# A change to a kernel

A Trainium2 kernel in raw Bass. Each change is traced through the code before it is run; then its result is given, and at the end why.

## The inputs

From the reference program:

~~~python
kernel_name = 'mk_conv_preact_d2_conv_nchw128_68fb1d'
~~~

The reference program's inputs, by name, type and shape:

~~~text
x: float32 [4, 128, 128, 128]
L0_conv_ln_w: float32 [128]
L0_conv_ln_b: float32 [128]
L0_conv_W_in: float32 [512, 128]
L0_conv_conv_w: float32 [256, 4]
L0_conv_conv_b: float32 [256]
L0_conv_W_xproj: float32 [40, 256]
L0_conv_W_dt: float32 [256, 8]
L0_conv_b_dt: float32 [256]
L0_conv_A_log: float32 [256, 16]
L0_conv_D: float32 [256]
L0_conv_W_out: float32 [128, 256]
L1_conv_weight: float32 [128, 1152]
L1_conv_offset_w: float32 [18, 128, 3, 3]
L1_conv_mask_w: float32 [9, 128, 3, 3]
~~~

## The kernel

This version passes the check below. Parts that the changes do not touch are left out, as marked.

~~~python
from contextlib import ExitStack
import numpy as np
import concourse.bass as bass
from concourse import mybir
F32 = mybir.dt.float32
I32 = mybir.dt.int32
U32 = mybir.dt.uint32
ALU = mybir.AluOpType
ACT = mybir.ActivationFunctionType
P = 128
NB, C, H, W = 4, 128, 128, 128
L = H * W
DI, NH = 256, 2
NS, R = 16, 8
KC = 4
XR = R + 2 * NS
T = 512
NJ = L // T
ROWS = T // W
GN = 4
NG = NS // GN
EPS = 1e-5
KK = 9
NO = 3 * KK
TW = W + 3
LO, HI = -2.0, 128.0
def wait(eng, sem, value):
    if not isinstance(value, int) or value > 0:
        eng.wait_ge(sem, value)
def build(nc, A, out):
    x_img = A["x"].rearrange("b c h w -> b c (h w)")
    out_img = out.rearrange("b c h w -> b c (h w)")
    x1_dram = nc.dram_tensor("x1_dram", (NB, C, L), F32).ap()
    bc_dram = nc.dram_tensor("bc_dram", (NB, 2, NS, T), F32).ap()
    g_dram = nc.dram_tensor("g_dram", (NB, C, (H + 2) * W), F32).ap()
    table = nc.dram_tensor("table", (NB * TW * TW, 4 * C), F32).ap()
    with ExitStack() as keep:
        def kept(name, shape, dt=F32):
            return keep.enter_context(nc.sbuf_tensor(name, shape, dt))
        K = {
            "ident": kept("ident", [P, P]),
            "group_mean": kept("group_mean", [P, P]),
            "eps": kept("eps", [P, 1]),
            "affine1": kept("affine1", [P, 2, NB]),
            "affine2": kept("affine2", [P, 2, NB]),
            "stats2": kept("stats2", [P, NB, NJ * 6]),
        }
        with ExitStack() as layer0:
            def held(name, shape, dt=F32):
                return layer0.enter_context(nc.sbuf_tensor(name, shape, dt))
            M = {
                "center": held("center", [P, P]),
                "center_b": held("center_b", [P, NB, P]),
                "shift_b": held("shift_b", [P, NB]),
                "mean_all": held("mean_all", [P, P]),
# ... lines 56 to 66 stand in the diff
            mamba_block(nc, x_img, x1_dram, bc_dram, K, M)
        gn2_block(nc, K, g_dram, table)
        table_block(nc, K, x1_dram, g_dram, table)
        deform_block(nc, A, K, x1_dram, g_dram, table, out_img)
class Names:
    def __init__(self, nc, ctx):
        self.nc, self.ctx = nc, ctx
    def sem(self, name):
        return self.ctx.enter_context(self.nc.semaphore(name))
    def sb(self, name, shape, dt=F32):
        return self.ctx.enter_context(self.nc.sbuf_tensor(name, shape, dt))
    def ps(self, name, shape):
        return self.ctx.enter_context(self.nc.psum_tensor(name, shape, F32))
def affine_pe(pe, K, mv, psum, mv_ready, spread_ready, mean_out, var_out):
    pe.wait_ge(mv_ready, 1)
    pe.matmul(psum[:, 0:NB], K["group_mean"][:, :], mv[:, :, 0], start=True, stop=True).then_inc(mean_out, 1)
    pe.wait_ge(spread_ready, 1)
    pe.matmul(psum[:, NB:2 * NB], K["group_mean"][:, :], mv[:, :, 1], start=True, stop=True).then_inc(var_out, 1)
def affine_dve(dve, link, mv, psum, tmp, affine, mv_ready, spread_ready, mean_out, root_ready):
    dve.wait_ge(mean_out, 1)
    link(dve.tensor_copy(tmp[:, 0, :], psum[:, 0:NB]))
    link(dve.tensor_tensor(tmp[:, 1, :], mv[:, :, 0], tmp[:, 0, :], ALU.subtract))
    link(dve.tensor_tensor(tmp[:, 1, :], tmp[:, 1, :], tmp[:, 1, :], ALU.mult))
    dve.tensor_tensor(mv[:, :, 1], mv[:, :, 1], tmp[:, 1, :], ALU.add).then_inc(spread_ready, 1)
    dve.wait_ge(root_ready, 1)
    link(dve.reciprocal(affine[:, 0, :], tmp[:, 2, :]))
    link(dve.tensor_tensor(tmp[:, 1, :], tmp[:, 0, :], affine[:, 0, :], ALU.mult))
    link(dve.tensor_scalar(affine[:, 1, :], tmp[:, 1, :], -1.0, None, ALU.mult))
def gn1_block(nc, A, x_img, K, M):
    XT = 4 * T
    with ExitStack() as ctx:
        n = Names(nc, ctx)
        xin = n.sb("gn1_x", [P, NB, XT])
        stats = n.sb("gn1_stats", [P, NB, NJ * 6])
        mv = n.sb("gn1_mv", [P, NB, 2])
        tmp = n.sb("gn1_tmp", [P, 3, NB])
        a_log = n.sb("a_log", [P, NH, NS])
# ... lines 104 to 110 stand in the diff
        loaded = [n.sem(f"gn1_loaded{b}") for b in range(NB)]
        weights = n.sem("weights_loaded")
        stats_done = n.sem("gn1_stats_done")
        mv_ready, spread_ready = n.sem("gn1_mv_ready"), n.sem("gn1_spread_ready")
        mean_out, var_out, root_ready = n.sem("gn1_mean_out"), n.sem("gn1_var_out"), n.sem("gn1_root")
        affine_ready, bias_out, shift_out = n.sem("gn1_affine"), n.sem("bias_out"), n.sem("shift_out")
        exp_ready, chain = n.sem("a_exp_ready"), n.sem("gn1_chain")
        block = ctx.enter_context(nc.Block())
        loads = [(K["ident"][:, :], A["ident"]), (K["group_mean"][:, :], A["group_mean"]),
                 (M["center"][:, :], A["center"]), (M["mean_all"][:, :], A["mean_all"]),
                 (w_raw[:, :], A["w_in"]), (M["w_x"][:, :, :], A["w_x"].rearrange("(h p) m -> p h m", p=P)),
                 (M["w_dt"][:, :], A["w_dt"]), (M["w_out"][:, :, :], A["w_out"].rearrange("(h p) m -> p h m", p=P)),
                 (M["vecs"][:, :, 0:1], A["conv_b"].rearrange("(h p o) -> p h o", p=P, o=1)),
                 (M["vecs"][:, :, 1:2], A["b_dt"].rearrange("(h p o) -> p h o", p=P, o=1)),
                 (a_log[:, :, :], A["a_log"].rearrange("(h p) m -> p h m", p=P)),
# ... lines 126 to 132 stand in the diff
            for b in range(NB):
                sp.dma_start(xin[:, b, :], x_img[b, :, 0:XT]).then_inc(loaded[b], 16)
            with sp.Fori(1, NL) as j:
                for b in range(NB):
                    sp.wait_ge(stats_done, j * NB + (b + 1 - NB))
                    sp.dma_start(xin[:, b, :], x_img[b, :, bass.ds(j * XT, XT)]).then_inc(loaded[b], 16)
        @block.scalar
        def _(act):
            with nc.allow_non_contiguous_dma(reason="vectors, once"):
                for dst, src in loads:
                    act.dma_start(dst, src).then_inc(weights, 16)
            act.wait_ge(weights, 16 * len(loads))
            nc.scalar.activation(M["a_neg"][:, :, :], a_log[:, :, :], ACT.Exp).then_inc(exp_ready, 1)
            act.wait_ge(var_out, 1)
            nc.scalar.activation(tmp[:, 2, :], psum[:, NB:2 * NB], ACT.Sqrt, bias=K["eps"][:, :]).then_inc(root_ready, 1)
        @block.tensor
        def _(pe):
            pe.wait_ge(weights, 16 * len(loads))
            affine_pe(pe, K, mv, psum, mv_ready, spread_ready, mean_out, var_out)
            for m in range(4):
                last = pe.matmul(bias_psum[:, m:m + 1], w_raw[:, m * P:(m + 1) * P], ln_wb[:, 1:2],
                                 start=True, stop=True)
            last.then_inc(bias_out, 1)
            pe.wait_ge(affine_ready, 1)
            pe.matmul(shift_psum[:, 0:NB], M["center"][:, :], K["affine1"][:, 1, :], start=True, stop=True)\
                .then_inc(shift_out, 1)
        @block.vector
        def _(dve):
            count = [0]
            def link(ins):
                count[0] += 1
                ins.then_inc(chain, 1)
                dve.wait_ge(chain, count[0])
            link(dve.memset(K["eps"][:, :], EPS))
            def chunk(j):
                for b in range(NB):
                    dve.wait_ge(loaded[b], j * 16 + 16)
                    for q in range(XT // T):
                        at = (j * (XT // T) + q) * 6
                        where = slice(at, at + 6) if isinstance(at, int) else bass.ds(at, 6)
                        last = dve.bn_stats(stats[:, b, where], xin[:, b, q * T:(q + 1) * T])
                    last.then_inc(stats_done, 1)
            for j in range(NL):
                chunk(j)
            dve.wait_ge(stats_done, NL * NB)
            for b in range(NB):
                last = dve.bn_aggr(mv[:, b, :], stats[:, b, :])
            link(last)
            dve.wait_ge(weights, 16 * len(loads))
            dve.sem_inc(mv_ready, 1)
            affine_dve(dve, link, mv, psum, tmp, K["affine1"], mv_ready, spread_ready, mean_out, root_ready)
            dve.sem_inc(affine_ready, 1)
            for b in range(NB):
                dve.tensor_scalar(M["center_b"][:, b, :], M["center"][:, :], K["affine1"][:, 0, b:b + 1], None, ALU.mult)
            dve.tensor_scalar(M["w_in"][:, :], w_raw[:, :], ln_wb[:, 0:1], None, ALU.mult)
# ... lines 188 to 194 stand in the diff
            dve.tensor_copy(M["bias_in"][:, :], bias_psum[:, 0:4])
            dve.wait_ge(shift_out, 1)
            link(dve.tensor_copy(M["shift_b"][:, :], shift_psum[:, 0:NB]))
def mamba_block(nc, x_img, x1_dram, bc_dram, K, M):
    RA, RD, RH, RP = 2, 2, 4, 4
    FS = 11
    with ExitStack() as ctx:
# ... lines 202 to 213 stand in the diff
        soft = n.sb("soft_tail", [P, NH, T])
        relu = n.sb("soft_relu", [P, NH, T])
        Bb = n.sb("B_rows", [P, NS, T])
        Cb = n.sb("C_rows", [P, NS, T])
        dbu = n.sb("dBu", [P, RD, NH, T])
        hs = n.sb("states", [P, RH, NH, T])
        pr = n.sb("states_C", [P, RP, NH, T])
        carry = n.sb("carry", [P, NB, NS, NH])
        yg = n.sb("y_gated", [P, NH, T])
        dA = n.ps("dA", [P, RA, NH, T])
        y = n.ps("y", [P, NH, T])
        front = n.ps("front", [P, 2, T])
        x_loaded = [n.sem(f"x_loaded{b}") for b in range(NB)]
        x1_stored = [n.sem(f"x1_stored{b}") for b in range(NB)]
        bc_stored = n.sem("bc_stored")
        b_landed = [n.sem(f"b_landed{g}") for g in range(NG)]
        c_landed = [n.sem(f"c_landed{g}") for g in range(NG)]
        init_done = n.sem("init_done")
        pe_front = n.sem("pe_front")
        act_front = n.sem("act_front")
        rstd_ready = n.sem("rstd_ready")
        xn_ready = n.sem("xn_ready")
        soft_ready = n.sem("soft_ready")
        delta_ready = n.sem("delta_ready")
        du_ready = n.sem("du_ready")
        dA_ready = n.sem("dA_ready")
        dbu_made = n.sem("dbu_made")
        scanned = n.sem("scanned")
# ... lines 242 to 247 stand in the diff
        x1_counted = n.sem("x1_counted")
        soft_steps = n.sem("soft_steps")
        sp_pause = n.sem("sp_pause")
        dve_pause = n.sem("dve_pause")
        block = ctx.enter_context(nc.Block())
        def px(j):
            return slice(j * T, (j + 1) * T) if isinstance(j, int) else bass.ds(j * T, T)
        def later(j, b, k):
            return (j + (b + k) // NB, (b + k) % NB) if (b + k) // NB else (j, b + k)
        def schedule(eng, prologue, iteration):
            prologue()
            with eng.Fori(0, NJ - 1) as j:
                iteration(j, False)
            iteration(NJ - 1, True)
        @block.sync
        def _(sp):
            def load_x(j, b):
                sp.dma_start(xt[:, b, :], x_img[b, :, px(j)]).then_inc(x_loaded[b], 16)
            def move_bc(j, b):
                U = j * NB + b
                sp.wait_ge(act_front, U * FS + 10)
                sp.dma_start(bc_dram[b].rearrange("s n t -> (s n) t"), xdbl[R:XR, :]).then_inc(bc_stored, 16)
                sp.wait_ge(bc_stored, U * 16 + 16)
                sp.sem_inc(sp_pause, 1)
                for g in range(NG):
                    for s, dst, sem, made in ((0, Bb, b_landed, dbu_made), (1, Cb, c_landed, p_made)):
                        sp.wait_ge(made, U * NS + GN * (g + 1))
                        rows = bc_dram[b, s, g * GN:(g + 1) * GN, :]
                        sp.dma_start(dst[:, g * GN:(g + 1) * GN, :],
                                     rows.unsqueeze(0).to_broadcast([P, GN, T])).then_inc(sem[g], 16)
            def after_tail(j, b, last):
                U = j * NB + b
                sp.wait_ge(x1_added, U + 3)
                sp.dma_start(x1_dram[b, :, px(j)], xt[:, b, :]).then_inc(x1_stored[b], 16)
                if not last:
                    sp.wait_ge(x1_counted, U + 1)
                    sp.wait_ge(x1_stored[b], j * 16 + 16)
                    load_x(j + 1, b)
            def prologue():
                for b in range(NB):
                    load_x(0, b)
                move_bc(0, 0)
            def iteration(j, last):
                for b in range(NB):
                    if b > 0:
                        after_tail(j, b - 1, last)
                    if not (last and b == NB - 1):
                        move_bc(*later(j, b, 1))
                after_tail(j, NB - 1, last)
                if last:
                    for b in range(NB):
                        sp.wait_ge(x1_stored[b], 16 * NJ)
            schedule(sp, prologue, iteration)
        @block.scalar
        def _(act):
            def part_a(j, b, stage):
                V = j * NB + b
                if stage == 0:
                    act.wait_ge(pe_front, V * FS + 1)
                    nc.scalar.activation(sq[:, :], front[:, 0, :], ACT.Square, bias=M["shift_b"][:, b:b + 1])\
# ... lines 308 to 346 stand in the diff
                    nc.scalar.activation(soft[:, :, :], soft[:, :, :], ACT.Ln, bias=1.0).then_inc(soft_ready, 1)
            def keep(j, b, m):
                idx = (j * NB + b) * NS + m
                act.wait_ge(scanned, idx + 3)
                nc.scalar.activation(carry[:, b, m, :], hs[:, m % RH, :, T - 1], ACT.Copy).then_inc(h_kept, 1)
            def step(j, b, m):
                idx = (j * NB + b) * NS + m
                if m == 0:
                    act.wait_ge(delta_ready, j * NB + b + 1)
                act.wait_ge(scanned, idx + 1)
                for h in range(NH):
                    last = nc.scalar.activation(dA[:, m % RA, h, :], delta[:, b % 2, h, :], ACT.Exp,
                                                scale=M["a_neg"][:, h, m:m + 1])
                last.then_inc(dA_ready, 1)
            def prologue():
# ... lines 362 to 374 stand in the diff
                        if m >= 2:
                            keep(j, b, m - 2)
# ... lines 377 to 386 stand in the diff
        @block.gpsimd
        def _(pool):
            def step(j, b, m):
                U = j * NB + b
                if m == 0:
                    pool.wait_ge(du_ready, U + 1)
                if m % GN == 0:
                    pool.wait_ge(b_landed[m // GN], U * 16 + 16)
# ... lines 395 to 406 stand in the diff
            def stage(j, b, k):
                V, s = j * NB + b, b % 2
                if k == 0:
                    pe.wait_ge(x_loaded[b], j * 16 + 16)
                    pe.wait_ge(act_front, V * FS + 1)
                    last = pe.matmul(front[:, 0, :], M["center_b"][:, b, :], xt[:, b, :], start=True, stop=True)
                elif k == 1:
                    pe.wait_ge(act_front, V * FS + 2)
                    last = pe.matmul(front[:, 1, :], M["mean_all"][:, :], sq[:, :], start=True, stop=True)
                elif k in (2, 3, 4, 5):
                    if k == 2:
# ... lines 418 to 430 stand in the diff
                elif k == 8:
                    pe.wait_ge(act_front, V * FS + 9)
                    for h in range(NH):
                        last = pe.matmul(front[0:XR, 0, :], M["w_x"][:, h, :], u[:, s, h, :],
                                         start=h == 0, stop=h == NH - 1)
                else:
                    h = k - 9
                    pe.wait_ge(act_front, V * FS + 10)
                    last = pe.matmul(front[:, k % 2, :], M["w_dt"][:, h * P:(h + 1) * P], xdbl[0:R, :],
                                     start=True, stop=True)
                last.then_inc(pe_front, 1)
            def tail(j, b, bank_free):
                U = j * NB + b
                pe.wait_ge(gated, U + 2)
                pe.wait_ge(*bank_free)
# ... lines 446 to 486 stand in the diff
            def norm(j, b):
                V = j * NB + b
                dve.wait_ge(rstd_ready, V + 1)
                dve.scalar_tensor_tensor(out=xn[:, :], in0=front[:, 0, :], scalar=M["shift_b"][:, b:b + 1],
                                         in1=rstd[:, :], op0=ALU.add, op1=ALU.mult).then_inc(xn_ready, 1)
            def deltas(j, b):
# ... lines 493 to 500 stand in the diff
                dve.wait_ge(dbu_made, idx + NS + 1)
                dve.wait_ge(h_kept, idx + 1)
                for h in range(NH):
                    last = dve.tensor_tensor_scan(hs[:, m % RH, h, :], dA[:, m % RA, h, :], dbu[:, m % RD, h, :],
                                                  carry[:, b, m, h:h + 1], ALU.mult, ALU.add)
                last.then_inc(scanned, 1)
            def times_c(j, b, m):
                U = j * NB + b
                if m % GN == 0:
                    dve.wait_ge(c_landed[m // GN], U * 16 + 16)
                dve.wait_ge(scanned, U * NS + m + 3)
                dve.wait_ge(p_used, U * NS + m + 1)
                dve.tensor_tensor(pr[:, m % RP, :, :], hs[:, m % RH, :, :], Cb[:, m:m + 1, :].to_broadcast([P, NH, T]),
                                  ALU.mult).then_inc(p_made, 1)
# ... lines 515 to 521 stand in the diff
                dve.tensor_tensor(xt[:, b, :], xt[:, b, :], front[:, 1, :], ALU.add).then_inc(x1_added, 1)
                dve.wait_ge(x1_added, U + 3)
                dve.sem_inc(dve_pause, 1)
                where = slice(j * 6, j * 6 + 6) if isinstance(j, int) else bass.ds(j * 6, 6)
                dve.bn_stats(K["stats2"][:, b, where], xt[:, b, :]).then_inc(x1_counted, 1)
            def prologue():
                dve.sem_inc(scanned, 2)
                dve.sem_inc(p_made, NS)
                dve.sem_inc(p_used, RP)
                dve.sem_inc(gated, 1)
                dve.sem_inc(x1_added, 2)
                dve.memset(carry[:, :, :, :], 0.0).then_inc(init_done, 1)
                dve.memset(xin[:, :, :, 0:KC - 1], 0.0).then_inc(init_done, 1)
                dve.wait_ge(init_done, 2)
                norm(0, 0)
                deltas(0, 0)
                norm(0, 1)
            def iteration(j, last):
                for b in range(NB):
                    for m in range(NS):
# ... lines 542 to 554 stand in the diff
                add_x(j, NB - 1)
            schedule(dve, prologue, iteration)
def gn2_block(nc, K, g_dram, table):
    FZ = 2 * TW * 4 * C // P
    with ExitStack() as ctx:
        n = Names(nc, ctx)
        mv = n.sb("gn2_mv", [P, NB, 2])
        tmp = n.sb("gn2_tmp", [P, 3, NB])
        zeros = n.sb("zeros", [P, FZ])
        psum = n.ps("gn2_psum", [P, T])
        zero_ready, zeroed = n.sem("zero_ready"), n.sem("zeroed")
        mv_ready, spread_ready = n.sem("gn2_mv_ready"), n.sem("gn2_spread_ready")
        mean_out, var_out, root_ready = n.sem("gn2_mean_out"), n.sem("gn2_var_out"), n.sem("gn2_root")
        chain = n.sem("gn2_chain")
        block = ctx.enter_context(nc.Block())
        rows = table.rearrange("(b y x) c -> b y (x c)", b=NB, y=TW)
        @block.sync
        def _(sp):
            sp.wait_ge(zero_ready, 1)
            count = 0
            for b in range(NB):
                for y in (0, TW - 2):
                    flat = rows[b, y:y + 2, :].rearrange("y (q f) -> (y q) f", q=P // 2)
                    sp.dma_start(flat, zeros[:, :]).then_inc(zeroed, 16)
                    count += 16
                for y in (0, H + 1):
                    sp.dma_start(g_dram[b, :, y * W:(y + 1) * W], zeros[:, 0:W]).then_inc(zeroed, 16)
                    count += 16
            sp.wait_ge(zeroed, count)
            for b in range(NB):
                for x in (0, TW - 2):
                    sp.dma_start(rows[b, 1:P + 1, x * 4 * C:(x + 2) * 4 * C], zeros[:, 0:8 * C]).then_inc(zeroed, 16)
                    count += 16
            sp.wait_ge(zeroed, count)
        @block.scalar
        def _(act):
            act.wait_ge(var_out, 1)
            nc.scalar.activation(tmp[:, 2, :], psum[:, NB:2 * NB], ACT.Sqrt, bias=K["eps"][:, :]).then_inc(root_ready, 1)
        @block.tensor
        def _(pe):
            affine_pe(pe, K, mv, psum, mv_ready, spread_ready, mean_out, var_out)
        @block.vector
        def _(dve):
            count = [0]
            def link(ins):
                count[0] += 1
                ins.then_inc(chain, 1)
                dve.wait_ge(chain, count[0])
            dve.memset(zeros[:, :], 0.0).then_inc(zero_ready, 1)
            for b in range(NB):
                last = dve.bn_aggr(mv[:, b, :], K["stats2"][:, b, :])
            last.then_inc(mv_ready, 1)
            affine_dve(dve, link, mv, psum, tmp, K["affine2"], mv_ready, spread_ready, mean_out, root_ready)
def table_block(nc, K, x1_dram, g_dram, table):
    with ExitStack() as ctx:
        n = Names(nc, ctx)
        xa = n.sb("x1_in", [P, 2, T])
        ga = n.sb("g_chan", [P, 2, T])
        gt = n.sb("g_pix", [P, 2, ROWS, C])
        tp = n.ps("g_turned", [P, 2, ROWS, C])
        loaded = [n.sem(f"x1_loaded{s}") for s in range(2)]
        g_stored = [n.sem(f"g_stored{s}") for s in range(2)]
        t_stored = [n.sem(f"t_stored{s}") for s in range(2)]
        g_ready, turned, copied = n.sem("g_ready"), n.sem("turned"), n.sem("copied")
        block = ctx.enter_context(nc.Block())
        spots = table.rearrange("(b y x) c -> b x y c", b=NB, y=TW)
        def schedule(eng, iteration):
            iteration(0)
            with eng.Fori(1, NJ) as j:
                iteration(j)
        def span(start, size):
            return slice(start, start + size) if isinstance(start, int) else bass.ds(start, size)
        @block.sync
        def _(sp):
            def iteration(j):
                for b in range(NB):
                    V, s = j * NB + b, b % 2
                    wait(sp, g_ready, V - 1)
                    sp.dma_start(xa[:, s, :], x1_dram[b, :, span(j * T, T)]).then_inc(loaded[s], 16)
                    sp.wait_ge(g_ready, V + 1)
# ... lines 635 to 639 left out
        def _(act):
            def iteration(j):
                for b in range(NB):
# ... lines 643 to 647 left out
                    nc.scalar.activation(ga[:, s, :], xa[:, s, :], ACT.Identity, bias=K["affine2"][:, 1, b:b + 1],
                                         scale=K["affine2"][:, 0, b:b + 1]).then_inc(g_ready, 1)
            schedule(act, iteration)
        @block.tensor
        def _(pe):
            def iteration(j):
                for b in range(NB):
# ... lines 655 to 657 left out
                    for r in range(ROWS):
                        last = pe.transpose(tp[:, s, r, :], ga[:, s, r * W:(r + 1) * W], K["ident"][:, :])
# ... lines 660 to 685 left out
def deform_block(nc, A, K, x1_dram, g_dram, table, out_img):
    RG, RS, RV, RT = 4, 2, 2, 2
    with ExitStack() as ctx:
# ... lines 689 to 727 left out
        def later(j, b, k):
            return (j + (b + k) // NB, (b + k) % NB) if (b + k) // NB else (j, b + k)
# ... lines 730 to 739 left out
        def _(sp):
# ... lines 741 to 752 left out
            def prologue():
                sp.dma_start(w_off[:, :, :], A["w_off"]).then_inc(weights, 16)
                sp.dma_start(w_tap[:, :, :], A["w_tap"]).then_inc(weights, 16)
                sp.dma_start(base[:, :, :], A["base"]).then_inc(weights, 16)
# ... lines 757 to 760 left out
            def iteration(j, first, last):
                for b in range(NB):
                    if not (first and b == 0):
                        store(*before(j, b))
                        if not (last and b == NB - 1):
                            load_x(*later(j, b, 1))
                    if not (last and b >= NB - 2):
                        sp.wait_ge(off_out, j * NB + b + 1)
                        sp.sem_inc(sp_pause, 1)
                        load_slab(*later(j, b, 2))
# ... lines 771 to 791 left out
        def _(act):
# ... lines 793 to 800 left out
            def iteration(j, first, last):
                for b in range(NB):
                    for k in range(KK):
# ... lines 804 to 808 left out
                        if k == 3 and not (last and b == NB - 1):
                            masks(*later(j, b, 1))
            schedule(act, prologue, iteration, lambda: None)
        @block.tensor
        def _(pe):
# ... lines 814 to 822 left out
            def turn(j, b, k):
# ... lines 824 to 826 left out
                for r in range(ROWS):
                    for q in range(2):
                        last = pe.matmul(vp[:, (b * KK + k) % RV, r * W:(r + 1) * W],
                                         S[:, (b * KK + k) % RS, r, q * C:(q + 1) * C], K["ident"][:, :],
# ... lines 831 to 843 left out
            def iteration(j, first, last):
                for b in range(NB):
                    for k in range(KK):
# ... lines 847 to 849 left out
                        if k == 1 and not (last and b == NB - 1):
                            offsets(*later(j, b, 1))
# ... lines 852 to 854 left out
        def _(dve):
            def positions(j, b):
# ... lines 857 to 864 left out
                link(dve.tensor_tensor(pos[:, :, :], raw, base[:, :, :], ALU.add))
# ... lines 866 to 871 left out
                link(dve.scalar_tensor_tensor(out=flat[:, :, :], in0=cell[:, :, 0:KK], scalar=float(TW),
                                              in1=cell[:, :, KK:2 * KK], op0=ALU.mult, op1=ALU.add))
                link(dve.tensor_scalar(index[:, s, :, :].rearrange("p k r -> p r k"), flat[:, :, :],
                                       float(b * TW * TW + 2 * TW + 2), None, ALU.add))
                link(dve.tensor_scalar(rest[:, :, :], frac[:, :, :], -1.0, 1.0, ALU.mult, ALU.add))
                link(dve.tensor_tensor(wy[:, 0, :, :], rest[:, :, 0:KK], mask[:, :, :], ALU.mult))
                link(dve.tensor_tensor(wy[:, 1, :, :], frac[:, :, 0:KK], mask[:, :, :], ALU.mult))
                dve.sem_inc(pos_ready, 1)
                for q in range(4):
                    side = (rest, frac)[q % 2][:, :, KK:2 * KK]
                    last = dve.tensor_tensor(wts[:, s, :, :, q].rearrange("p k r -> p r k"), wy[:, q // 2, :, :], side,
                                             ALU.mult)
                link(last)
                if b == NB - 1:
                    link(dve.tensor_scalar(base[:, :, 0:KK], base[:, :, 0:KK], float(ROWS), None, ALU.add))
# ... lines 887 to 890 left out
            def weigh(j, b, k):
# ... lines 892 to 896 left out
                dve.tensor_tensor(g, g, w, ALU.mult).then_inc(weighted, 1)
            def pair(j, b, k):
# ... lines 899 to 902 left out
                dve.tensor_tensor(S[:, (b * KK + k) % RS, :, :], g[:, :, 0:2 * C], g[:, :, 2 * C:4 * C], ALU.add)\
                    .then_inc(added, 1)
            def finish(j, b):
# ... lines 906 to 908 left out
                dve.tensor_tensor(xr[:, s, :], xr[:, s, :], acc[:, s, :], ALU.add).then_inc(finished, 1)
# ... lines 910 to 915 left out
            def iteration(j, first, last):
                for b in range(NB):
                    for k in range(KK):
# ... lines 919 to 923 left out
                        if k == 4 and not (last and b == NB - 1):
                            positions(*later(j, b, 1))
# ... lines 926 to 929 left out
def kernel(**inputs):
# ... lines 931 to 942 left out
    arrays = {
        "x": f["x"],
        "ident": eye,
# ... lines 946 to 952 left out
        "a_log": f["L0_conv_A_log"], "skip": f["L0_conv_D"], "w_out": f["L0_conv_W_out"].T,
# ... lines 954 to 962 left out
~~~

## The check

Each version is built for the chip and then run in the instruction-level simulator with its race detector on. The run must end, and the outputs must be finite and agree with the reference within bounds. A version can fail by a data race, a semaphore race, a deadlock, NaN or inf, wrong values, a read of memory that it has not written, or a refusal by the build. The simulator fills memory that was never written with NaN and refuses most reads of bytes that still belong to an earlier tile. The race detector takes semaphore waits and drains, with what follows from them, as order. Queue order serves between TensorE's matmuls and transposes, except in the row-tile case below; on another engine it does not order a compute instruction's write after an earlier compute instruction's read, whatever the distance. It also counts as data races, when nothing orders them, two engines on one PSUM bank and 32-partition quadrant, reads included; two matmuls from different row tiles of one tiling mode into one bank and quadrant; and two Pool instructions in which different Q7 cores both read or both write the same 16 partitions, the cores being counted from each operand's start partition. A wait on an engine's compute instruction covers its earlier compute instructions. Most reads of SBUF or PSUM bytes last written under another tensor's name are refused, padding included.

## Change 1, to the kernel above

~~~diff
--- before.py
+++ after.py
@@ -56,11 +56,10 @@
                 "w_in": held("w_in", [P, 2 * DI]),
                 "bias_in": held("bias_in", [P, 4]),
                 "conv_diag": held("conv_diag", [P, NH, KC, P]),
-                "skip_diag": held("skip_diag", [P, NH, P]),
                 "w_x": held("w_x", [P, NH, XR]),
                 "w_dt": held("w_dt", [R, DI]),
                 "w_out": held("w_out", [P, NH, C]),
-                "vecs": held("vecs", [P, NH, 2]),
+                "vecs": held("vecs", [P, NH, 3]),
                 "a_neg": held("a_neg", [P, NH, NS]),
             }
             gn1_block(nc, A, x_img, K, M)
@@ -104,7 +103,6 @@
         ln_wb = n.sb("ln_wb", [P, 2])
         w_raw = n.sb("w_raw", [P, 2 * DI])
         taps = n.sb("conv_taps", [P, NH, KC])
-        skip = n.sb("skip", [P, NH])
         psum = n.ps("gn1_psum", [P, T])
         bias_psum = n.ps("bias_psum", [P, T])
         shift_psum = n.ps("shift_psum", [P, T])
@@ -126,7 +124,7 @@
                  (ln_wb[:, 0:1], A["ln_w"].rearrange("(p o) -> p o", o=1)),
                  (ln_wb[:, 1:2], A["ln_b"].rearrange("(p o) -> p o", o=1)),
                  (taps[:, :, :], A["conv_w"].rearrange("(h p) k -> p h k", p=P)),
-                 (skip[:, :], A["skip"].rearrange("(h p) -> p h", p=P))]
+                 (M["vecs"][:, :, 2:3], A["skip"].rearrange("(h p o) -> p h o", p=P, o=1))]
         NL = L // XT
         @block.sync
         def _(sp):
@@ -188,7 +186,6 @@
             for h in range(NH):
                 for k in range(KC):
                     dve.tensor_scalar(M["conv_diag"][:, h, k, :], K["ident"][:, :], taps[:, h, k:k + 1], None, ALU.mult)
-                dve.tensor_scalar(M["skip_diag"][:, h, :], K["ident"][:, :], skip[:, h:h + 1], None, ALU.mult)
             dve.wait_ge(exp_ready, 1)
             dve.tensor_scalar(M["a_neg"][:, :, :], M["a_neg"][:, :, :], -1.0, None, ALU.mult)
             dve.wait_ge(bias_out, 1)
@@ -202,12 +199,11 @@
         n = Names(nc, ctx)
         xt = n.sb("x_tile", [P, NB, T])
         sq = n.sb("squares", [P, T])
-        lnv = n.sb("ln_var", [P, T])
         rstd = n.sb("rstd", [P, T])
         xn = n.sb("x_norm", [P, T])
         xin = n.sb("x_inner", [P, NB, NH, KC - 1 + T])
         u = n.sb("u", [P, 2, NH, T])
-        sz = n.sb("gate", [P, 2, NH, T])
+        sz = n.sb("gate", [P, NB, NH, T])
         delta = n.sb("delta", [P, 2, NH, T])
         du = n.sb("delta_u", [P, 2, NH, T])
         xdbl = n.sb("x_dbl", [XR, T])
@@ -242,6 +238,7 @@
         h_kept = n.sem("h_kept")
         p_made = n.sem("p_made")
         p_used = n.sem("p_used")
+        skipped = n.sem("skipped")
         gated = n.sem("gated")
         wo_out = n.sem("wo_out")
         x1_added = n.sem("x1_added")
@@ -308,39 +305,41 @@
                         .then_inc(act_front, 1)
                 elif stage == 1:
                     act.wait_ge(pe_front, V * FS + 2)
-                    nc.scalar.activation(lnv[:, :], front[:, 1, :], ACT.Ln, bias=K["eps"][:, :]).then_inc(act_front, 1)
+                    nc.scalar.activation(rstd[:, :], front[:, 1, :], ACT.Ln, bias=K["eps"][:, :]).then_inc(act_front, 1)
                     act.wait_ge(act_front, V * FS + 3)
-                    nc.scalar.activation(rstd[:, :], lnv[:, :], ACT.Exp, scale=-0.5).then_inc(rstd_ready, 1)
+                    nc.scalar.activation(rstd[:, :], rstd[:, :], ACT.Exp, scale=-0.5).then_inc(rstd_ready, 1)
+                elif stage in (2, 3):
+                    h = stage - 2
+                    act.wait_ge(pe_front, V * FS + 3 + h)
+                    nc.scalar.activation(xin[:, b, h, KC - 1:], front[:, h, :], ACT.Identity,
+                                         bias=M["bias_in"][:, h:h + 1]).then_inc(act_front, 1)
                 else:
-                    for h in range(NH):
-                        act.wait_ge(pe_front, V * FS + 3 + h)
-                        nc.scalar.activation(xin[:, b, h, KC - 1:], front[:, h, :], ACT.Identity,
-                                             bias=M["bias_in"][:, h:h + 1]).then_inc(act_front, 1)
+                    h = stage - 4
+                    act.wait_ge(pe_front, V * FS + 5 + h)
+                    nc.scalar.activation(sz[:, b, h, :], front[:, h, :], ACT.Identity,
+                                         bias=M["bias_in"][:, 2 + h:3 + h]).then_inc(act_front, 1)
             def part_b(j, b, stage):
                 V, s = j * NB + b, b % 2
                 if stage == 0:
-                    for h in range(NH):
-                        act.wait_ge(pe_front, V * FS + 5 + h)
-                        nc.scalar.activation(sz[:, s, h, :], front[:, h, :], ACT.Identity,
-                                             bias=M["bias_in"][:, 2 + h:3 + h]).then_inc(act_front, 1)
-                elif stage == 1:
                     act.wait_ge(act_front, V * FS + 7)
-                    nc.scalar.activation(sz[:, s, :, :], sz[:, s, :, :], ACT.Silu)
+                    nc.scalar.activation(sz[:, b, :, :], sz[:, b, :, :], ACT.Silu)
                     for h in range(NH):
                         act.wait_ge(pe_front, V * FS + 7 + h)
                         nc.scalar.activation(u[:, s, h, :], front[:, h, :], ACT.Silu,
                                              bias=M["vecs"][:, h, 0:1]).then_inc(act_front, 1)
+                    nc.scalar.preload_act_table_set("natural_log_exp_and_others")
                     nc.scalar.activation(xin[:, b, :, 0:KC - 1], xin[:, b, :, T:], ACT.Copy)
-                elif stage == 2:
+                elif stage == 1:
                     act.wait_ge(pe_front, V * FS + 9)
                     nc.scalar.activation(xdbl[:, :], front[0:XR, 0, :], ACT.Copy).then_inc(act_front, 1)
+                elif stage in (2, 3):
+                    h = stage - 2
+                    act.wait_ge(pe_front, V * FS + 10 + h)
+                    nc.scalar.activation(soft[:, h, :], front[:, 1 - h, :], ACT.Abs, bias=M["vecs"][:, h, 1:2])\
+                        .then_inc(soft_steps, 1)
+                    nc.scalar.activation(relu[:, h, :], front[:, 1 - h, :], ACT.Relu, bias=M["vecs"][:, h, 1:2])\
+                        .then_inc(act_front, 1)
                 else:
-                    for h in range(NH):
-                        act.wait_ge(pe_front, V * FS + 10 + h)
-                        nc.scalar.activation(soft[:, h, :], front[:, 1 - h, :], ACT.Abs, bias=M["vecs"][:, h, 1:2])\
-                            .then_inc(soft_steps, 1)
-                        nc.scalar.activation(relu[:, h, :], front[:, 1 - h, :], ACT.Relu, bias=M["vecs"][:, h, 1:2])\
-                            .then_inc(act_front, 1)
                     act.wait_ge(soft_steps, V * 3 + 2)
                     nc.scalar.activation(soft[:, :, :], soft[:, :, :], ACT.Exp, scale=-1.0).then_inc(soft_steps, 1)
                     act.wait_ge(soft_steps, V * 3 + 3)
@@ -362,13 +361,16 @@
                 act.sem_inc(act_front, 1)
                 act.sem_inc(h_kept, RH)
                 act.wait_ge(init_done, 2)
-                for stage in range(3):
+                nc.scalar.preload_act_table_set("natural_log_exp_and_others")
+                for stage in range(6):
                     part_a(0, 0, stage)
-                for stage in range(4):
+                for stage in range(5):
                     part_b(0, 0, stage)
-                for stage in range(3):
+                for stage in range(2):
                     part_a(0, 1, stage)
-            B_AT, A_AT = {5: 0, 8: 1, 9: 2, 11: 3}, {12: 0, 13: 1, 15: 2}
+            B_AT = {7: (0,), 10: (1,), 11: (2,), 12: (3, 4)}
+            A_AT = {13: (0,), 15: (1,)}
+            LATE_AT = {0: (2, 3), 1: (4, 5)}
             def iteration(j, last):
                 for b in range(NB):
                     for m in range(NS):
@@ -377,10 +379,14 @@
                         elif b > 0:
                             keep(j, b - 1, NS - 2 + m)
                         step(j, b, m)
-                        if m in B_AT and not (last and b == NB - 1):
-                            part_b(*later(j, b, 1), B_AT[m])
-                        if m in A_AT and not (last and b >= NB - 2):
-                            part_a(*later(j, b, 2), A_AT[m])
+                        if not (last and b == NB - 1):
+                            for stage in LATE_AT.get(m, ()):
+                                part_a(*later(j, b, 1), stage)
+                            for stage in B_AT.get(m, ()):
+                                part_b(*later(j, b, 1), stage)
+                        if not (last and b >= NB - 2):
+                            for stage in A_AT.get(m, ()):
+                                part_a(*later(j, b, 2), stage)
                 for m in range(NS - 2, NS):
                     keep(j, NB - 1, m)
             schedule(act, prologue, iteration)
@@ -395,12 +401,19 @@
                 pool.wait_ge(scanned, U * NS + m + 1)
                 nc.gpsimd.tensor_tensor(dbu[:, m % RD, :, :], du[:, b % 2, :, :],
                                         Bb[:, m:m + 1, :].to_broadcast([P, NH, T]), ALU.mult).then_inc(dbu_made, 1)
+            def delta_u(j, b):
+                pool.wait_ge(delta_ready, j * NB + b + 1)
+                nc.gpsimd.tensor_tensor(du[:, b % 2, :, :], delta[:, b % 2, :, :], u[:, b % 2, :, :], ALU.mult)\
+                    .then_inc(du_ready, 1)
             def prologue():
                 pool.sem_inc(dbu_made, NS)
+                delta_u(0, 0)
             def iteration(j, last):
                 for b in range(NB):
                     for m in range(NS):
                         step(j, b, m)
+                    if not (last and b == NB - 1):
+                        delta_u(*later(j, b, 1))
             schedule(pool, prologue, iteration)
         @block.tensor
         def _(pe):
@@ -418,13 +431,13 @@
                         pe.wait_ge(xn_ready, V + 1)
                     elif k >= 4:
                         pe.wait_ge(act_front, V * FS + k)
-                    if k == 5:
-                        pe.wait_ge(x1_added, V + 1)
                     last = pe.matmul(front[:, k % 2, :], M["w_in"][:, (k - 2) * P:(k - 1) * P], xn[:, :],
                                      start=True, stop=True)
                 elif k in (6, 7):
                     h = k - 6
                     pe.wait_ge(act_front, V * FS + k)
+                    if k == 7:
+                        pe.wait_ge(x1_added, V + 1)
                     for t in range(KC):
                         last = pe.matmul(front[:, k % 2, :], M["conv_diag"][:, h, t, :], xin[:, b, h, t:t + T],
                                          start=t == 0, stop=t == KC - 1)
@@ -446,41 +459,39 @@
                 for h in range(NH):
                     last = pe.matmul(front[:, 1, :], M["w_out"][:, h, :], yg[:, h, :], start=h == 0, stop=h == NH - 1)
                 last.then_inc(wo_out, 1)
-            def begin(j, b):
-                pe.wait_ge(gated, j * NB + b + 1)
-                for h in range(NH):
-                    pe.matmul(y[:, h, :], M["skip_diag"][:, h, :], u[:, b % 2, h, :], start=True, stop=False)
             def step(j, b, m):
                 idx = (j * NB + b) * NS + m
                 pe.wait_ge(p_made, idx + NS + 1)
+                if m == 0:
+                    pe.wait_ge(gated, j * NB + b + 1)
                 for h in range(NH):
-                    last = pe.matmul(y[:, h, :], K["ident"][:, :], pr[:, m % RP, h, :], start=False, stop=m == NS - 1)
+                    last = pe.matmul(y[:, h, :], K["ident"][:, :], pr[:, m % RP, h, :], start=m == 0, stop=m == NS - 1)
                 last.then_inc(p_used, 1)
             def prologue():
                 pe.wait_ge(init_done, 2)
                 for k in range(FS):
                     stage(0, 0, k)
-                for k in range(4):
+                for k in range(6):
                     stage(0, 1, k)
-            B_AT = {1: (4, 5), 2: (6,), 3: (7,), 6: (8,), 7: (9, 10)}
-            A_AT = {8: (0,), 10: (1,), 13: (2, 3)}
+            B_AT = {2: (7,), 6: (8,), 8: (9, 10)}
+            A_AT = {9: (0,), 11: (1,), 13: (2,), 14: (3,), 15: (4, 5)}
             def iteration(j, last):
                 for b in range(NB):
                     U = j * NB + b
+                    if not (last and b == NB - 1):
+                        stage(*later(j, b, 1), 6)
                     if b > 0:
-                        done = (U + 1) * FS if last and b == NB - 1 else (U + 1) * FS + 5
-                        tail(j, b - 1, (act_front, done))
-                    begin(j, b)
+                        tail(j, b - 1, (act_front, (U + 1) * FS + (0 if last and b == NB - 1 else 7)))
                     for m in range(NS):
                         step(j, b, m)
-                        if m in B_AT and not (last and b == NB - 1):
-                            for k in B_AT[m]:
+                        if not (last and b == NB - 1):
+                            for k in B_AT.get(m, ()):
                                 stage(*later(j, b, 1), k)
-                        if m in A_AT and not (last and b >= NB - 2):
-                            for k in A_AT[m]:
+                        if not (last and b >= NB - 2):
+                            for k in A_AT.get(m, ()):
                                 stage(*later(j, b, 2), k)
                 U = j * NB + NB - 1
-                tail(j, NB - 1, (x1_added, U + 2) if last else (act_front, (U + 2) * FS + 5))
+                tail(j, NB - 1, (x1_added, U + 2) if last else (act_front, (U + 2) * FS + 7))
             schedule(pe, prologue, iteration)
         @block.vector
         def _(dve):
@@ -493,8 +504,6 @@
                 V, s = j * NB + b, b % 2
                 dve.wait_ge(soft_ready, V + 1)
                 dve.tensor_tensor(delta[:, s, :, :], relu[:, :, :], soft[:, :, :], ALU.add).then_inc(delta_ready, 1)
-                dve.wait_ge(delta_ready, V + 1)
-                dve.tensor_tensor(du[:, s, :, :], delta[:, s, :, :], u[:, s, :, :], ALU.mult).then_inc(du_ready, 1)
             def scan(j, b, m):
                 idx = (j * NB + b) * NS + m
                 dve.wait_ge(dA_ready, idx + 1)
@@ -515,7 +524,12 @@
             def gate(j, b):
                 U = j * NB + b
                 dve.wait_ge(p_used, (U + 1) * NS + RP)
-                dve.tensor_tensor(yg[:, :, :], y[:, :, :], sz[:, b % 2, :, :], ALU.mult).then_inc(gated, 1)
+                for h in range(NH):
+                    last = dve.scalar_tensor_tensor(out=yg[:, h, :], in0=u[:, b % 2, h, :], scalar=M["vecs"][:, h, 2:3],
+                                                    in1=y[:, h, :], op0=ALU.mult, op1=ALU.add)
+                last.then_inc(skipped, 1)
+                dve.wait_ge(skipped, U + 1)
+                dve.tensor_tensor(yg[:, :, :], yg[:, :, :], sz[:, b, :, :], ALU.mult).then_inc(gated, 1)
             def add_x(j, b):
                 U = j * NB + b
                 dve.wait_ge(wo_out, U + 1)
@@ -542,13 +556,13 @@
                         scan(j, b, m)
                         if m > 0:
                             times_c(j, b, m - 1)
-                        if m == 2 and b > 0:
+                        if m == 1 and b > 0:
                             gate(j, b - 1)
                         if m == 3 and b > 0:
                             add_x(j, b - 1)
-                        if m == 11 and not (last and b == NB - 1):
+                        if m == 13 and not (last and b == NB - 1):
                             deltas(*later(j, b, 1))
-                        if m == 13 and not (last and b >= NB - 2):
+                        if m == 14 and not (last and b >= NB - 2):
                             norm(*later(j, b, 2))
                     times_c(j, b, NS - 1)
                 gate(j, NB - 1)
~~~

### Trace

1. Hunks in order.
- `skip_diag` goes; `vecs` grows to [P, NH, 3].
- The `skip` tile goes, and its load now fills `vecs[:, :, 2:3]`.
- The `skip_diag` scaling goes.
- `lnv` goes; `sz` grows from 2 to NB slots.
- New semaphore `skipped`.
- ACT: Ln and Exp both use `rstd`; stages are split and re-timed; table preloads are added.
- Pool takes over `du` in `delta_u`.
- PE: `begin` goes, step 0 starts `y`, the `x1_added` wait moves from k=5 to k=7, tail counts change, stages are re-timed.
- DVE: `deltas` loses `du`; `gate` adds u*skip from SBUF; gate, deltas and norm move.

2. Space. Bytes per partition in the mamba block:
- K: 512+512+4+32+32+3072 = 4164.
- M: 512+2048+16+512+2048+16+4096+320+1024+1024+24+128 = 11768.
- Block: xt 8192, sq, rstd and xn 6144, xin 16480, u 8192, sz 16384, delta and du 16384, xdbl 2048, soft and relu 8192, Bb and Cb 65536, dbu 8192, hs and pr 32768, carry 512, yg 4096 = 193120.

The total is 209052. The Trainium skill's SBUF page gives about 208 KiB usable, so about 3,800 bytes remain; rounding of the few small tiles costs under a hundred. PSUM is 4+2+2 = 8 banks, unchanged. It fits.

3. `act_front` values. The start is 1. For unit V the values reached are: Square +2, Ln +3, xin halves +4 and +5, gate halves +6 and +7, u halves +8 and +9, xdbl +10, Relu +11 and +12. That is 11 increments, FS. ACT order: in iteration U, LATE finishes A of U+1 at m=0,1, B of U+1 follows at m=7..12, then A stages 0,1 of U+2 at m=13,15. Units never interleave, so every count keeps its meaning, `move_bc`'s `U * FS + 10` included.

4. Front banks. k=4 waits +4 (xin half 0 read bank 0), k=5 +5, k=6 +6, k=7 +7, k=8 +9, k=9 and k=10 +10. Does the tail find bank 1 free? In iteration U it runs after k=5 of U+1 and waits `(U+1)*FS+7`, the reader of k=5. The end tail runs after k=5 of U+2 and waits `(U + 2) * FS + 7`. In the final unit's iteration, the tail waits `(U+1)*FS`, which is Relu h=0 of unit U, the reader of bank 1 after k=9. The last tail waits `x1_added` U+2, that is add_x(U-1). All are exact.

5. The moved `x1_added` wait: between tail(U-1) and k=7 of U+1, PE only writes bank 0 (k=6) and y. k=7 waits V+1 = U+2, and add_x(U') brings the count to U'+3, so add_x(U-1) has read bank 1. Closed by `if k == 7`.

6. Deadlock, start. PE's prologue stops at k=4 of unit 1, needing `act_front` 15. ACT leaves its prologue after stage 1 of unit 1, runs step 0 (`scanned` starts at 2, deltas(0,0) is done), then stages 2,3. At m=1 it needs `scanned` 2, met, and runs stages 4,5. PE gets through.

7. Deadlock, middle trip U. tail(U-1) needs ACT m=1, which needs only scan(U-1,15), and gate(U-1) at DVE m=1, whose `p_used` comes from a PE step already passed. PE k=7 at m=2 needs add_x at DVE m=3; times_c(2) comes before it. k=8 at m=6 needs ACT m=7, so scan 5; PE having done step 6 lets times_c run to 10. k=9 needs ACT m=10; k=0 at m=9 needs Relu at ACT m=12, so scan 10.

Is norm at DVE m=14 too early, since Exp is at ACT m=15? ACT m=15 needs scan 13 and keep 13, both possible before norm, and k=1 at PE m=11, which follows times_c(11) and ACT m=13. PE k=2 at m=13 then waits for norm; step 13 needs times_c(13), issued before norm. No cycle.

8. Deadlock, end of a j trip. DVE's add_x(NB-1) waits for the end tail, which waits on ACT's m=1 of the next trip. That needs `scanned` through scan(U,15), done before gate; `delta_ready` came at m=13. PE k=4,5 advance with ACT's LATE stages. No scan of the new trip is required. It proceeds.

9. u, two slots, is now read late by gate. gate(U-1) reads slot (U-1)%2 at DVE m=1 of U; ACT rewrites it for U+1 at m=7. Half 0 waits only on k=6 in `pe_front`, so what orders it after gate? ACT's own step 7 waited `scanned` through scan(U,5), which follows gate on DVE. For b=NB-1 gate runs still earlier. The u data reach gate through `soft_ready`.

10. sz: unit U+1 is written at ACT m=1 of U, while gate(U-1) may be running at DVE m=1. Two slots would collide; `sz[:, b, ...]` with NB slots puts them apart, and the previous user is four units back. The in-place Silu waits `V * FS + 7`.

11. rstd: Ln for V at ACT m=15 of V-2 overwrites what norm(V-1) read at m=14 of V-3; the `scanned` waits cover that. In the prologue, stage 2 of unit 0 waits `pe_front` 3, which follows norm(0,0). Exp in place waits +3, the Ln itself. xn is rewritten after `p_used` covers the old k=5.

12. Pool. delta_u(U+1) at the end of U writes the du slot read by Pool's steps of U-1. Queue order does not serve, but step(U,15) waited scan(U,13), which waited on `dbu_made` past all of U-1. Operands are SBUF, 128 partitions from 0, so each core keeps its own 16. u and delta arrive through `delta_ready`; step 0 waits `du_ready` U+1, one increment per unit. delta is overwritten by DVE after `dA_ready` and `dbu_made` cover the old readers.

13. gate. scalar_tensor_tensor has one PSUM input (y), u in SBUF and a [P,1] scalar: legal. `skipped` rises once per unit and is waited at U+1 before the in-place product. yg's former reader, tail, was waited through `wo_out` in add_x. y: PE step 0 waits `gated` U+1, after both STTs; `start=m == 0` clears each h in its own bank. The value is (y + u*skip)*silu(z), as before.

14. `vecs` column 2 is filled under `weights`, and the load count is unchanged; the whole gn1 block precedes its reader. xin's Copy is read long before the next write to that slot, with later ACT waits on `act_front` and `soft_steps` between. The preload names a set holding Exp and Ln; what the builder does with that call is not printed, and Silu still follows from another set. The Trainium skill's ScalarE page says the back end inserts a load before each activation needing one, so values stand.

15. Weighing: no fault was found. The riskiest new access is gate's late read of u, closed by `act.wait_ge(scanned, idx + 1)` at m=7. Residual risk lies in the about 3,800 bytes of slack and the preload call. The forecast is that the version passes.

Verdict before the run: it passes the check (chance of passing: 88 in 100).

### Result

The version passed the check.

## Why change 1 passed

A near version deadlocked:

~~~text
DeadlockException: Deadlock detected!
simulate(): machine quiescent with 18 timeline(s) still parked — deadlock:
  Core 0: DVE waits for PE, PE waits for ACT, ACT waits for DVE.
  The program has branches, so an instruction said to be still to come may never run.
  Core 0: DVE is stuck at I-4194 (TensorTensor, kernel.py:536): wo_out (Sem149) is 3 and must be >= 4. PE I-2574 (Matmult, kernel.py:460) adds 1 on each pass of its loop, and PE is stuck in that loop at I-2993; 7 more instructions would add to it.
  Core 0: PE is stuck at I-2993 (Matmult, kernel.py:460): act_front (Sem135) is 61 and must be >= 62. ACT I-736 (Activation, kernel.py:314) adds 1 o
~~~

From that version to this one:

~~~diff
--- before.py
+++ after.py
@@ -371,5 +371,5 @@
             B_AT = {7: (0,), 10: (1,), 11: (2,), 12: (3, 4)}
             A_AT = {13: (0,), 15: (1,)}
-            LATE_AT = {0: (2, 3), 1: (4,), 2: (5,)}
+            LATE_AT = {0: (2, 3), 1: (4, 5)}
             def iteration(j, last):
                 for b in range(NB):
~~~

The tightest place is the end of a trip. DVE's `add_x(j, NB - 1)` waits for `wo_out` before the next trip's first scan. The tail that raises it waits `(act_front, (U + 2) * FS + 7)`, the second gate half of unit U+2, which ACT copies in the next trip. That copy must therefore need no scan of that trip.

`LATE_AT = {0: (2, 3), 1: (4, 5)}` ensures this. `step` at m=1 of unit U+1 waits `scanned` (U+1)*16+2; with the initial 2, scan(U,15) supplies it, and DVE issues that before `add_x`.

The near version puts stage 5 at m=2. With U=3 the tail needs 5*11+7 = 62. Stage 4 of unit 5 leaves 61, the message's "61 and must be >= 62", and `wo_out` is 3 of 4. At m=2 of unit 4, `keep` for m=0 and then `step` both need `scanned` 67, but scan(3,15) leaves 66; scan(4,0) stands behind `add_x` on DVE. The message says ACT waits for DVE, and its printed part names no semaphore for that; `scanned` is the likely one.

The deciding rule comes from the code: a queue cannot pass an unmet wait, so no cycle of waits may form. Inside a trip stage 5 at m=2 would be safe, because `add_x` comes at m=3, after scan 0.

The trace in hindsight. Step 8 decided it: add_x(NB-1) needs the end tail, the tail needs ACT's m=1, and that needs only scan(U,15), "done before gate". This is the cycle in which the near version stops. Step 4's end-tail count is also confirmed, since U=3 gives 62.

Recounted: 209052 bytes and about 3,800 left, 11 `act_front` increments per unit, 15 needed against 14 at the start, scan 13 behind Pool's step 15.

Step 14 leaned on an unprinted builder call, the table preload; the pass settles that the build accepts it and the values hold in the simulator. The pass also settles the doubt about slack. Its effect on a chip was not run.

To carry over. When stages move between steps of a software pipeline, check the loop's trip boundary separately: a stage that the end-of-trip tail waits for must not sit behind a wait on work that another engine issues only after that tail.
